# A change to a kernel

A Trainium2 kernel in Tile. Each change is traced through the code before it is run; then its result is given, and at the end why.

## The inputs

From the reference program:

~~~python
kernel_name = 'mk_adj_resnorm_d4_adj_64_5ce835'
~~~

The reference program's inputs, by name, type and shape:

~~~text
x: float32 [3327, 64]
adj: float32 [3327, 3327]
L0_gnn_t: float32 [1]
L1_gnn_att_W: float32 [128, 1]
L1_gnn_att_b: float32 [1]
L2_gnn_W: float32 [2, 128, 64]
L3_gnn_weight: float32 [64, 64]
L3_gnn_bias: float32 [64]
~~~

## The kernel

This version passes the check below. Parts that the changes do not touch are left out, as marked.

~~~python
from contextlib import ExitStack
import numpy as np
import concourse.bass as bass
import concourse.tile as tile
from concourse import mybir
from concourse.masks import make_identity
from concourse._compat import with_exitstack
F32 = mybir.dt.float32
BF16 = mybir.dt.bfloat16
I16 = mybir.dt.int16
I32 = mybir.dt.int32
AF = mybir.ActivationFunctionType
ALU = mybir.AluOpType
AX = mybir.AxisListType
PSUM = bass.MemoryType.PSUM
P = 128
N = 3327
NB = 26
NP = NB * P
D = 64
CW = 416
HALF = NP // 2
NBH = NB // 2
def slot(jb):
    return 2 * (jb % NBH) + jb // NBH
CPH = HALF // CW
QW = NP // 4
CPQ = QW // CW
EARLY = 4
LATE = 2
UNDER_WAY = 4
LN_EPS = 1e-5
MIN_NORM = 1e-15
ATANH_MAX = float(np.float32(1.0 - 1e-7))
MAX_NORM = 1.0 - 0.004
MIN_DIST2 = 1e-7
MAX_EXP = 43.0
NEAR_VAR = 0.05
MIN_VAR = 1e-6
LOG_NORM = float(np.arctanh(np.float64(ATANH_MAX)))
CUBIC_LEAD = -0.4082944518361063
CUBIC_ROOT = -1.39229596292
CUBIC_SHIFT = 0.0453813261445
CUBIC_REST = 1.75705840270866
NEIGH = 100
GROUP = 3
LEAD = 3
AHEAD = 3
STEP = float(2**7)
# ... lines 50 to 61 left out
):
    nc = tc.nc
    const = ctx.enter_context(tc.tile_pool(name="const", bufs=1))
    small = ctx.enter_context(tc.tile_pool(name="small", bufs=2))
    xpool = ctx.enter_context(tc.tile_pool(name="xpool", bufs=2))
    early = ctx.enter_context(tc.tile_pool(name="early", bufs=1))
    x0 = xpool.tile([P, NB, D], F32, tag="x", name="x0")
# ... lines 69 to 72 left out
    ident = const.tile([P, P], F32, name="ident")
    make_identity(nc, ident)
    lj = const.tile([P, NB, D], F32, name="lj")
# ... lines 76 to 81 left out
    ones = const.tile([P, 1], F32, name="ones")
    nc.vector.memset(ones, 1.0)
    attw_dg = const.tile([P, 4], F32, name="attw_dg")
    nc.vector.memset(attw_dg, 0.0)
    attb_sb = const.tile([P, 1], F32, name="attb_sb")
# ... lines 87 to 93 left out
    warm = const.tile([P, 1], F32, name="warm_r")
    nc.scalar.activation(warm, ones, AF.Sqrt)
    w2_dg = const.tile([P, 4, P], F32, name="w2_dg")
    w3_dg = const.tile([P, P], F32, name="w3_dg")
    b3_sb = const.tile([P, 1], F32, name="b3_sb")
# ... lines 99 to 101 left out
    attw_sb = const.tile([D, 2], F32, name="attw_sb")
    with nc.allow_non_contiguous_dma(reason="two short columns"):
        for h in range(2):
            rows = slice(h * D, (h + 1) * D)
            nc.scalar.dma_start(
                w2_dg[rows, :, rows], w2.rearrange("k (t p) d -> p (k t) d", p=D)
            )
            nc.scalar.dma_start(w3_dg[rows, rows], w3)
        nc.scalar.dma_start(b3_sb[:D, :], b3.rearrange("(d o) -> d o", o=1))
        nc.scalar.dma_start(attw_sb, att_w.rearrange("(t d) o -> d (t o)", d=D))
    real = const.tile([P, NB], F32, name="real")
# ... lines 113 to 117 left out
    tri_f = const.tile([P, P], F32, name="tri_f")
# ... lines 119 to 127 left out
    center = const.tile([P, P], F32, name="center")
    nc.vector.memset(center, 0.0)
    for h in range(2):
        rows = slice(h * D, (h + 1) * D)
        nc.vector.memset(center[rows, rows], -1.0 / D)
    nc.vector.tensor_tensor(center, center, ident, ALU.add)
    center2 = const.tile([P, D], F32, name="center2")
    nc.vector.tensor_tensor(center2, center[:, :D], center[:, D:], ALU.add)
    all_m = const.tile([P, P], F32, name="all_m")
    nc.vector.tensor_copy(all_m, ident)
    for h in range(2):
        rows, last = slice(h * D, (h + 1) * D), slice((h + 1) * D - 1, (h + 1) * D)
        nc.vector.tensor_scalar(all_m[rows, last], ident[rows, last], -1.0, None, ALU.add)
    tri = const.tile([P, P], BF16, name="tri")
    nc.vector.tensor_copy(tri, tri_f)
    rest = const.tile([P, P], BF16, name="rest")
    nc.vector.tensor_scalar(rest, tri_f, -1.0, -STEP, ALU.mult, ALU.add)
    def block(pool, jb, **kw):
        at = pool.tile([P, NP], F32, **kw)
        nc.sync.dma_start(at, adjT[jb * P : (jb + 1) * P, :])
        return at
    kept = {jb: block(early, jb, name=f"kept_{jb}") for jb in range(NB - EARLY, NB)}
    def bc(v, width=D):
        return v.unsqueeze(2).to_broadcast([P, NB, width])
    def stat(tag):
        return small.tile([P, NB], F32, tag=tag, name=tag)
    def dot(nat, a, b, tag):
        prod = nat.tile([P, NB, D], F32, tag="prod", name=f"prod_{tag}")
        if a is b:
            nc.scalar.activation(prod, a, AF.Square)
        else:
            nc.vector.tensor_tensor(prod, a, b, ALU.mult)
        r = stat(tag)
        nc.vector.tensor_reduce(r, prod, axis=AX.X, op=ALU.add)
        return r
    def rsqrt(v, tag, w=NB):
        r0 = stat(f"{tag}_r0")[:, :w]
        nc.scalar.activation(r0, v, AF.Sqrt)
        nc.vector.reciprocal(r0, r0)
        t = stat(f"{tag}_t")[:, :w]
        nc.vector.tensor_tensor(t, v, r0, ALU.mult)
        nc.vector.tensor_tensor(t, t, r0, ALU.mult)
        nc.vector.tensor_scalar(t, t, -0.5, 1.5, ALU.mult, ALU.add)
        r = stat(f"{tag}_r")[:, :w]
        nc.vector.tensor_tensor(r, r0, t, ALU.mult)
        return r
    def layernorm(nat, h, xn):
        mean = stat("ln_mean")
        nc.vector.tensor_reduce(mean, h, axis=AX.X, op=ALU.add)
        nc.vector.tensor_scalar(mean, mean, 1.0 / D, None, ALU.mult)
        nc.vector.tensor_tensor(h, h, bc(mean), ALU.subtract)
        var = dot(nat, h, h, "ln_var")
        nc.vector.tensor_scalar(var, var, 1.0 / D, LN_EPS, ALU.mult, ALU.add)
        nc.vector.tensor_tensor(xn, h, bc(rsqrt(var, "ln")), ALU.mult)
    def to_columns(ps, src, width, dst, name):
        for g in range(0, NB, 4):
            n = min(4, NB - g)
            pt = ps.tile([P, 4 * P], F32, tag="pt", name=f"pt_{name}_{g}")
            for c in range(n):
                nc.tensor.transpose(pt[:width, c * P : (c + 1) * P], src[:, slot(g + c), :], ident)
            copy = nc.vector.tensor_copy if (g // 4) % 2 else nc.scalar.copy
            copy(dst[:width, g * P : (g + n) * P], pt[:width, : n * P])
    def by_half(v):
        return v.rearrange("p (n h) d -> p n h d", h=2)
    def stack_columns(ps, src, dst, name):
        pairs = by_half(src)
        for g in range(0, NBH, 4):
            n = min(4, NBH - g)
            pt = ps.tile([P, 4 * P], F32, tag="pt", name=f"pt_{name}_{g}")
# ... lines 197 to 204 left out
    def to_rows(ps, src, width, name):
        per = 512 // width
        for g, n in ((0, 7), (7, 6), (13, 7), (20, 6)):
            pt = ps.tile([P, per, width], F32, tag="pr", name=f"pr_{name}_{g}")
            for c in range(n):
                nc.tensor.transpose(
                    pt[:, c, :], src[:width, (g + c) * P : (g + c + 1) * P], ident[:width, :width]
                )
            yield g, n, pt[:, :n, :]
    @with_exitstack
    def layers(ctx, x2, kept, ready, ahead_ctx, strm):
        nat = ctx.enter_context(tc.tile_pool(name="nat", bufs=1))
        cols = ctx.enter_context(tc.tile_pool(name="cols", bufs=2))
        l3m = ctx.enter_context(tc.tile_pool(name="l3m", bufs=AHEAD + 3))
# ... lines 219 to 222 left out
        def to_stack(ps, src, dst, g, n, copy, name):
            pt = ps.tile([P, 4 * P], F32, tag="pt", name=f"pt_{name}_{g}")
            for c in range(n):
                nc.tensor.transpose(
                    pt[:, c * P : (c + 1) * P],
                    by_half(src)[:, g + c].rearrange("p h d -> p (h d)"), ident,
                )
            copy(dst[:, g * P : (g + n) * P], pt[:, : n * P])
        def node_products(ps, hT, w, g, n, name):
            pt = ps.tile([P, 4, 2, D], F32, tag="pn", name=f"pn_{name}_{g}")
            for c in range(n):
                nc.tensor.matmul(
                    pt[:, c].rearrange("p h d -> p (h d)"),
                    hT[:, (g + c) * P : (g + c + 1) * P], w, start=True, stop=True,
                )
            return pt[:, :n]
        x3 = xpool.tile([P, NB, D], F32, tag="x", name="x3")
        hT = cols.tile([P, HALF], F32, tag="hT", name="hT_0")
        with tc.tile_pool(name="l2p", bufs=2, space=PSUM) as l2p, tc.tile_pool(
            name="l2a", bufs=CPH, space=PSUM
        ) as l2a:
            for g, n in groups:
                to_stack(l2p, x2, hT, g, n, nc.scalar.copy, "x2")
            for k in range(2):
                hw = nat.tile([P, NB, D], F32, tag="hw", name=f"hw_{k}")
                nxt = cols.tile([P, HALF], F32, tag="hT", name=f"hT_{k + 1}")
                acc = [l2a.tile([P, CW], F32, tag="acc", name=f"acc2_{k}_{c}") for c in range(CPH)]
# ... lines 250 to 256 left out
                warm = small.tile([P, 1], F32, tag="warm", name=f"warm_{k}")
                nc.scalar.activation(warm, ones, AF.Tanh)
                def add(c, jb, at, last):
                    for h in range(2):
                        o = h * HALF + c * CW
                        nc.tensor.matmul(
                            acc[c][h * D : (h + 1) * D, :], hw[:, slot(jb), :], at[:, o : o + CW],
                            start=False, stop=last,
                        )
# ... lines 266 to 286 left out
        def masks(q):
            if q >= len(steps):
                return
            h, jb = steps[q]
            half = slice(h * HALF, (h + 1) * HALF)
            if jb in kept:
                at = kept[jb][:, half]
            else:
                at = l3w.tile([P, HALF], F32, tag="ah", bufs=4, name=f"ah_{h}_{jb}")
                nc.sync.dma_start(at, adjT[jb * P : (jb + 1) * P, half])
            mask[q] = l3m.tile([P, HALF], BF16, tag="mask", name=f"mask_{h}_{jb}")
            nc.vector.tensor_scalar(mask[q], at, 0.0, None, ALU.not_equal)
        def count(c, mat, q, start):
            for e in range(2):
                of = slice((2 * c + e) * CW, (2 * c + e + 1) * CW)
                nc.tensor.matmul(
                    cnt[c][:, e, :], mat, mask[q][:, of], start=start,
                    stop=(mat is tri), skip_group_check=True,
                )
        def read(q):
# ... lines 307 to 309 left out
            for c in range(2):
                w = l3w.tile(
# ... lines 312 to 318 left out
        def advance(c, q):
            if q + 1 >= len(steps):
                return
            first = steps[q + 1][1] == NB - 1
            if not first:
                count(c, rest, q, False)
            count(c, tri, q + 1, first)
        def rsqrt_of(v, w):
            nc.vector.tensor_scalar(v, v, 1.0 / D, LN_EPS, ALU.mult, ALU.add)
            return rsqrt(v, "ln", w)
        def spread(v, n):
            return v.unsqueeze(2).to_broadcast([P, n, D])
# ... lines 331 to 333 left out
        kept = {jb: at for jb, at in kept.items() if jb >= NB - EARLY}
        l3n = ctx.enter_context(tc.tile_pool(name="l3n", bufs=1, reuse_waits="tile"))
        hid = l3n.tile([P, NB, D], F32, name="hid")
        sq = l3n.tile([P, NB, D], F32, name="sq")
        var = stat("l_var")
        xT = cols.tile([P, HALF], F32, tag="hT", name="xT_3")
        s12 = l3n.tile([P, NB, 2, D], BF16, name="s12")
        s3 = l3n.tile([P, NB, D], BF16, name="s3")
        rr = nat.tile([P, NB, D], F32, tag="hw", name="rr")
        l3w = ctx.enter_context(tc.tile_pool(name="l3w", bufs=2, reuse_waits="tile"))
        l3c = ctx.enter_context(
            tc.tile_pool(name="l3c", bufs=1, space=PSUM, reuse_waits="tile")
        )
        cnt = [l3c.tile([P, 2, 512], F32, name=f"cnt_{c}")[:, :, :CW] for c in range(2)]
        with tc.tile_pool(name="l3t", bufs=4, space=PSUM, reuse_waits="tile") as l3t:
            def ps(name):
                return l3t.tile([P, 4 * P], F32, tag="ps", name=name)
# ... lines 351 to 363 left out
            def scaled(part):
                sl = slice(2 * part[-1][0], 2 * (part[0][0] + part[0][1]))
                r = rsqrt_of(var[:, sl], sl.stop - sl.start)
                for g, n in part:
                    s = slice(2 * g, 2 * (g + n))
                    o = s.start - sl.start
                    nc.vector.tensor_tensor(
                        x3[:, s], hid[:, s], spread(r[:, o : o + 2 * n], 2 * n), ALU.mult
                    )
            def turned(g, n, copy):
                pt = ps(f"pt_x3_{g}")
                for c in range(n):
                    nc.tensor.transpose(
                        pt[:, c * P : (c + 1) * P],
                        by_half(x3)[:, g + c].rearrange("p h d -> p (h d)"), ident,
                    )
                copy(xT[:, g * P : (g + n) * P], pt[:, : n * P])
# ... lines 381 to 393 left out
            def counts(q):
                read(q)
                for c in range(2):
                    advance(c, q)
# ... lines 398 to 415 left out
        l3a = ctx.enter_context(
            tc.tile_pool(name="l3a", bufs=2, space=PSUM, reuse_waits="tile")
        )
        acc, later = {}, []
        def acc_tile(name):
            return l3a.tile([P, 2, 512], F32, tag="acc", name=name)
        def products(q, c):
            h, jb = steps[q]
            first, last = jb == NB - 1, jb == 0
            if first:
                acc[h, c] = acc_tile(f"acc3_{h}_{c}")[:, :, :CW]
            def high(q, c):
                for e in range(2):
                    nc.tensor.matmul(
                        acc[h, c][:, e, :], s12[:, slot(jb)].rearrange("p t d -> p (t d)"),
                        ws[q, c][:, e, :], start=first, stop=last,
                    )
            later.append((q, c))
            if not last:
                high(q, c)
            if c and (len(later) == 2 * GROUP or last):
                for ql, cl in later:
                    for e in range(2):
                        nc.tensor.matmul(
                            acc[h, cl][e * D : (e + 1) * D, e, :], s3[:, slot(steps[ql][1]), :],
                            ws[ql, cl][:, e, :], start=False, stop=False,
                        )
                later.clear()
                if last:
                    high(q, 0)
                    high(q, 1)
        def sums_out(h):
            accT = cols.tile([P, HALF], F32, tag="hT", name=f"accT_{h}")
            to = [
                accT[:, 2 * c * CW : 2 * (c + 1) * CW].rearrange("p (e k) -> p e k", e=2)
                for c in range(2)
            ]
            nc.scalar.activation(to[0], acc[h, 0], AF.Identity, bias=b3_sb)
            nc.vector.tensor_scalar(to[1], acc[h, 1], b3_sb, None, ALU.add)
            return accT
        def half_out(h, accT):
# ... lines 457 to 463 left out
            v = small.tile([P, NBH], F32, tag="v_out", name=f"v_out_{h}")
# ... lines 465 to 505 left out
        for _ in half_out(1, sums_out(1)):
            pass
    with tc.tile_pool(name="l1", bufs=1) as l1:
        def l1_stat(name):
            return l1.tile([P, NB], F32, name=name)
        aa, g1, ga, xn, rxn, gs, gs2, gk, lpn = (
            l1_stat(name) for name in ("aa", "g1", "ga", "xn", "rxn", "gs", "gs2", "gk", "lpn")
        )
        s, gas, dl, al, xf, lf, rb = (
            l1_stat(name) for name in ("s", "gas", "dl", "al", "xf", "lf", "rb")
        )
        vq = l1.tile([P, 2, NB], F32, name="vq")
        r2 = l1.tile([P, 2, NB], F32, name="r2")
        flag = l1.tile([1, 1], I32, name="flag")
        xc = xpool.tile([P, NB, D], F32, tag="x", name="xc")
        vec, sca = nc.vector.tensor_tensor, nc.vector.tensor_scalar
        stt = nc.vector.scalar_tensor_tensor
        with tc.tile_pool(name="l1a", bufs=1) as l1a, tc.tile_pool(
            name="l1ap", bufs=1, space=PSUM
        ) as l1ap:
            v = l1a.tile([P, NB], F32, name="v")
            sums = l1a.tile([P, NB], F32, name="sums")
            sq = l1a.tile([P, NB, D], F32, name="sq_c")
            cT = l1a.tile([P, HALF], F32, name="cT")
# ... lines 530 to 532 left out
            for h in halves:
# ... lines 534 to 537 left out
                nc.scalar.activation(sq[:, h, :], xc[:, h, :], AF.Square)
                nc.gpsimd.tensor_tensor(
                    lj[:, h, : D - 1], xc[:, h, : D - 1],
                    xc[:, h, D - 1 : D].to_broadcast([P, NBH, D - 1]), ALU.subtract,
                )
            for h in halves:
# ... lines 544 to 548 left out
            lows = small.tile([P, 1], F32, tag="lows", name="lows")
            nc.vector.tensor_reduce(lows, low, axis=AX.X, op=ALU.add)
            root = l1a.tile([P, 2, NB], F32, name="root")
            nc.scalar.activation(root, vq, AF.Sqrt)
            pr = l1ap.tile([P, NBH, 2, 2], F32, name="pr")
            turned = []
            for i, g in enumerate(range(0, NBH, 4)):
                n = min(4, NBH - g)
                pt = l1ap.tile([P, 4 * P], F32, tag="pt", bufs=4, name=f"pt_c_{g}")
                for k in range(n):
                    nc.tensor.transpose(
                        pt[:, k * P : (k + 1) * P],
                        by_half(xc)[:, g + k].rearrange("p h d -> p (h d)"), ident,
                    )
                turned.append((g, n, pt))
                if i == 1:
                    n_low = l1ap.tile([1, 1], F32, name="n_low")
                    nc.tensor.matmul(n_low, lows, ones, start=True, stop=True)
            for g, n, pt in turned:
                nc.scalar.copy(cT[:, g * P : (g + n) * P], pt[:, : n * P])
                for k in range(g, g + n):
                    nc.tensor.matmul(
                        pr[:, k].rearrange("p h t -> p (h t)"), cT[:, k * P : (k + 1) * P],
                        attw_dg, start=True, stop=True,
                    )
            nc.scalar.activation(warm, ones, AF.Sigmoid)
            nc.vector.reciprocal(root, root)
            t = l1a.tile([P, 2, NB], F32, name="t")
# ... lines 577 to 580 left out
            sca(s, r2[:, 1], -0.45, None, ALU.mult)
# ... lines 582 to 585 left out
            prs = pr.rearrange("p n h t -> p (n h) t")
            stt(lf, prs[:, :, 0], -0.5 * LOG_NORM, r2[:, 0], op0=ALU.mult, op1=ALU.mult)
            stt(rb, prs[:, :, 1], -0.5 * LOG_NORM, r2[:, 0], op0=ALU.mult, op1=ALU.mult)
            sca(rb, rb, attb_sb, None, ALU.add)
        in_order.close()
        def near_sphere(mT):
            with tc.tile_pool(name="n1", bufs=1) as n1, tc.tile_pool(
                name="n1w", bufs=2
            ) as n1w, tc.tile_pool(name="n1c", bufs=1, space=PSUM) as n1c, tc.tile_pool(
                name="n1q", bufs=3, space=PSUM
            ) as n1q:
                ljT = n1.tile([P, NP], F32, name="ljT")
                ri = mT.rearrange("p (n d) -> p n d", d=D)
                riT = n1.tile([P, HALF], F32, name="riT")
                lb = n1.tile([P, NP], F32, name="lb")
                xv = n1.tile([P, NB, D], F32, name="xv")
                inv_s = stat("inv_s")
                lbh = lb.rearrange("p (h k) -> p h k", h=2)
                TW = [P, 2, CW]
                order = range(NB - 1, -1, -1)
                def load(cp, jb):
                    of = slice(cp * 2 * CW, (cp + 1) * 2 * CW)
                    if jb in kept:
                        return kept[jb].rearrange("p (h k) -> p h k", h=2)[:, :, of]
                    at = n1w.tile([P, 2, 2 * CW], F32, tag="at", bufs=4, name=f"at1_{cp}_{jb}")
                    rows = adjT[jb * P : (jb + 1) * P, :].rearrange("p (h k) -> p h k", h=2)
                    nc.sync.dma_start(at, rows[:, :, of])
                    return at
                tiles = [(cp, jb, ci) for cp in range(2) for jb in order for ci in range(2)]
                us, pqs, a_s, accs = {}, {}, {}, {}
                def attention(pair):
                    if pair >= len(tiles) // 2:
                        return
                    cp, jb, _ = tiles[2 * pair]
                    at, sl = load(cp, jb), slot(jb)
                    sg = n1w.tile([P, 2, 2 * CW], F32, tag="sg", name=f"sg_{pair}")
                    nc.scalar.activation(
                        sg, lbh[:, :, cp * 2 * CW : (cp + 1) * 2 * CW], AF.Sigmoid,
                        bias=rb[:, sl : sl + 1],
                    )
                    for ci in range(2):
                        of = slice(ci * CW, (ci + 1) * CW)
                        u = n1w.tile(TW, F32, tag="u", bufs=4, name=f"u_{pair}_{ci}")
                        nc.gpsimd.tensor_tensor(u, sg[:, :, of], at[:, :, of], ALU.mult)
                        us[2 * pair + ci] = u
                def products(t):
                    if t >= len(tiles):
                        return
                    cp, jb, ci = tiles[t]
                    ch = 2 * cp + ci
                    pq = n1q.tile([P, 2, 512], F32, tag="pq", name=f"pq_{t}")[:, :, :CW]
                    for h in range(2):
                        rows = slice(h * D, (h + 1) * D)
                        nc.tensor.matmul(
                            pq[:, h, :], ljT[rows, jb * P : (jb + 1) * P],
                            riT[rows, ch * CW : (ch + 1) * CW], start=True, stop=True,
                        )
                    pqs[t] = pq
                def linear(t):
                    if t >= len(tiles):
                        return
                    one = slice(slot(tiles[t][1]), slot(tiles[t][1]) + 1)
                    a_s[t] = n1w.tile(TW, F32, tag="a", bufs=3, name=f"a_{t}")
                    stt(a_s[t], pqs[t], dl[:, one], us.pop(t), op0=ALU.add, op1=ALU.mult)
                    nc.scalar.activation(
                        pqs[t], pqs[t], AF.Square, bias=al[:, one], scale=gas[:, one]
                    )
                def gather(t, extra=()):
                    cp, jb, ci = tiles[t]
                    w = n1w.tile(TW, F32, tag="v", name=f"v_{t}")
                    stt(w, pqs.pop(t), CUBIC_REST, a_s.pop(t), op0=ALU.add, op1=ALU.mult)
                    copies = prepare(f"t{t}", extra) if extra else []
                    if not extra:
                        products(t + 3)
                    if jb == order[0]:
                        accs[cp, ci] = n1c.tile(
                            [P, CW], F32, tag=f"acc{ci}", name=f"acc1_{cp}_{ci}"
                        )
                    for h in range(2):
                        nc.tensor.matmul(
                            accs[cp, ci][h * D : (h + 1) * D, :], xv[:, slot(jb), :], w[:, h, :],
                            start=(jb == order[0]), stop=(jb == order[-1]),
                        )
                    if extra:
                        products(t + 3)
                    for copy in copies:
                        copy()
                    if jb == order[-1]:
                        ch = 2 * cp + ci
                        copy = nc.vector.tensor_copy if ci else nc.scalar.copy
                        copy(mT[:, ch * CW : (ch + 1) * CW], accs[cp, ci])
                def left(pt, b, n):
                    for k in range(n):
                        sl = slot(b + k)
                        nc.tensor.matmul(
                            pt[:, k * P : (k + 1) * P], lf[:, sl : sl + 1].to_broadcast([P, P]),
                            ident, start=True, stop=True,
                        )
                    return lb[:, b * P : (b + n) * P], pt[:, : n * P]
                def right(pt, b, n):
                    for k in range(n):
                        for h in range(2):
                            nc.tensor.matmul(
                                pt[h * D : (h + 1) * D, k * P : (k + 1) * P],
                                lj[:, slot(b + k), :], ident, start=True, stop=True,
                            )
                    return ljT[:, b * P : (b + n) * P], pt[:, : n * P]
                def turn(pt, b, n):
                    for k in range(n):
                        nc.tensor.transpose(
                            pt[:, k * P : (k + 1) * P],
                            by_half(ri)[:, b + k].rearrange("p h d -> p (h d)"), ident,
                        )
                    return riT[:, b * P : (b + n) * P], pt[:, : n * P]
                def prepare(name, parts):
                    pt = n1q.tile([P, 2, 512], F32, tag="pq", name=f"prep_{name}")
                    copies = []
                    for k, (make, b, n) in enumerate(parts):
                        dst, src = make(pt[:, k], b, n)
                        copies.append(lambda to=nc.scalar.copy, dst=dst, src=src: to(dst, src))
                    return copies
                def rows_of_i(first, last, engine):
                    sl = slice(2 * first, 2 * last)
                    to = by_half(ri)[:, first:last].rearrange("p n h d -> p (n h) d")
                    engine.scalar_tensor_tensor(
                        to[:, :, : D - 1], xc[:, sl, : D - 1], -2.0,
                        gas[:, sl].unsqueeze(2).to_broadcast([P, sl.stop - sl.start, D - 1]),
                        op0=ALU.mult, op1=ALU.mult,
                    )
                later = {
# ... lines 716 to 724 left out
                ):
                    first = prepare("l0", ((left, 0, 4), (left, 13, 4)))
                    second = prepare("l1", ((left, 4, 3), (left, 17, 3)))
                    vec(gas, ga, s, ALU.mult)
                    stt(inv_s, vq[:, 1], -0.5 / 0.9, r2[:, 1], op0=ALU.mult, op1=ALU.mult)
                    nc.vector.tensor_copy(ri[:, :, D - 1], ga)
                    rows_of_i(0, 8, nc.vector)
                    stt(lj[:, :, D - 1], aa, 1.0, inv_s, op0=ALU.add, op1=ALU.mult)
                    first[0]()
                    second[0]()
                    first[1](nc.vector.tensor_copy)
                    second[1](nc.vector.tensor_copy)
                    third = prepare("r0", ((right, 22, 4), (turn, 0, 4)))
                    attention(0)
                    third[1](nc.vector.tensor_copy)
                    third[0]()
                    products(0)
                    fourth = prepare("r1", ((turn, 4, 4), (right, 18, 4)))
# ... lines 743 to 745 left out
                    fourth[0](nc.vector.tensor_copy)
                    products(1)
                    linear(0)
                    fourth[1]()
                    attention(1)
                    products(2)
                    stt(xf, gas, CUBIC_LEAD / -256.0, gas, op0=ALU.mult, op1=ALU.mult)
                    vec(xv, xc, bc(xf), ALU.mult)
                    vec(xv[:, :, D - 1], lj[:, :, D - 1], xf, ALU.mult)
                    for t in range(len(tiles)):
                        linear(t + 1)
                        gather(t, later.get(t, ()))
                        if t % 2 == 0:
                            attention(t // 2 + 2)
                        if t == 2:
                            rows_of_i(8, NBH, nc.vector)
                        if t == 40:
                            nc.vector.tensor_scalar(gs, g1, MIN_NORM, -256.0, ALU.max, ALU.mult)
                            vec(gk, gs, ga, ALU.mult)
                            vec(gs2, gs, gs, ALU.mult)
                            stt(rxn, r2[:, 0], -0.5, inv_s, op0=ALU.mult, op1=ALU.mult)
                            vec(xn, aa, rxn, ALU.mult)
        def near_end(mT, x2):
            with tc.tile_pool(name="l1e", bufs=1) as l1e, tc.tile_pool(
                name="l1m", bufs=4, space=PSUM
            ) as l1m, tc.tile_pool(name="l1t", bufs=1, space=PSUM) as l1t:
                groups = [(g, min(4, NBH - g)) for g in range(0, NBH, 4)]
                pms = []
                tt = l1t.tile([P, NBH, 2], F32, name="tt")
                prod = l1e.tile([P, NB, D], F32, name="prod_xm")
                sqm = l1e.tile([P, NB, D], F32, name="prod_mm")
                for g, n in groups:
                    pm = l1m.tile([P, 4, 2, D], F32, tag="pm", name=f"pm_{g}")
# ... lines 779 to 793 left out
                def st(tag):
                    return l1e.tile([P, NB], F32, name=f"e_{tag}")
                def of(op, a, b, tag):
                    r = st(tag)
                    vec(r, a, b, op)
                    return r
                def lin(a, scale, shift, tag, op=ALU.add):
                    r = st(tag)
                    sca(r, a, scale, shift, mul, op)
                    return r
# ... lines 804 to 839 left out
                vec(al, al, dn, mul)
                def norm2(al, be, tag):
                    r = of(mul, al, p, f"{tag}_r")
                    bea = of(mul, be, aa, f"{tag}_b")
                    stt(r, r, 2.0, bea, op0=mul, op1=add)
                    vec(r, r, be, mul)
                    t = of(mul, al, al, f"{tag}_t")
                    vec(t, t, q, mul)
                    vec(r, r, t, add)
                    return r
# ... lines 850 to 862 left out
                bx = l1e.tile([P, NB, D], F32, name="bx")
                for (g, n), pm in zip(groups, pms):
                    sl = slice(2 * g, 2 * (g + n))
                    def one(v):
                        return v[:, sl].unsqueeze(2).to_broadcast([P, 2 * n, D])
# ... lines 868 to 870 left out
        def any_norm(m, x1):
            vec(x1, xc, bc(s), ALU.mult)
            with tc.tile_pool(name="g0", bufs=1) as g0:
# ... lines 874 to 877 left out
            nc.vector.tensor_copy(rxn, rsqrt(xn2, "xn"))
# ... lines 879 to 893 left out
            with tc.tile_pool(name="g1", bufs=1) as gp:
                wl_neg = gp.tile([D, P], F32, name="wl_neg")
                nc.vector.memset(wl_neg, -1.0)
                sca(wl_neg, wl_neg, attw_sb[:, 0:1], None, ALU.mult)
                mT = gp.tile([D + 1, NP], F32, name="mTg")
                xv = gp.tile([P, NB, D + 1], F32, name="xvg")
                nrb = gp.tile([P, NB], F32, name="nrb")
                xrT = gp.tile([D + 2, NP], F32, name="xrT")
                xdT = gp.tile([D + 2, NP], F32, name="xdT")
                xeT = gp.tile([D + 2, NP], F32, name="xeT")
                lneg = gp.tile([P, NP], F32, name="lneg")
                a3 = aa.unsqueeze(2)
                with tc.tile_pool(name="g1a", bufs=1) as ga_, tc.tile_pool(
                    name="g1ap", bufs=2, space=PSUM
                ) as gap:
                    for k, (scale, dst) in enumerate(((1.0, xrT), (-2.0, xdT), (-2.0, xeT))):
                        aug = ga_.tile([P, NB, D + 2], F32, tag="aug", bufs=1, name=f"aug{k}")
# ... lines 911 to 917 left out
                    xtan = ga_.tile([P, NB, D], F32, name="xtan")
                    nc.vector.tensor_tensor(xtan, x1, bc(lpn), ALU.mult)
                    xtT = ga_.tile([D, NP], F32, name="xtT")
                    to_columns(gap, xtan, D, xtT, "xt")
                    for c in range(NP // CW):
                        pl = gap.tile([P, CW], F32, tag="pl", name=f"plg_{c}")
# ... lines 924 to 927 left out
                    pr = gap.tile([P, NB], F32, tag="prj", name="prj")
# ... lines 929 to 934 left out
                with tc.tile_pool(name="g1w", bufs=1) as gw, tc.tile_pool(
                    name="g1acc", bufs=1, space=PSUM
                ) as gacc, tc.tile_pool(name="g1p", bufs=2, space=PSUM) as gpp:
                    for q in range(NP // CW):
                        of = slice(q * CW, (q + 1) * CW)
                        acc = gacc.tile([D + 1, CW], F32, tag="acc", name=f"accg_{q}")
                        for jb in range(NB):
                            k = f"{q}_{jb}"
                            at = gw.tile([P, CW], F32, tag="at", bufs=2, name=f"atg_{k}")
                            nc.sync.dma_start(at, adjT[jb * P : (jb + 1) * P, of])
                            den = gpp.tile([P, CW], F32, tag="den", name=f"den_{k}")
                            dist = gpp.tile([P, CW], F32, tag="dist", name=f"dist_{k}")
# ... lines 947 to 949 left out
                            sg = gw.tile([P, CW], F32, tag="sg", name=f"sgg_{k}")
# ... lines 951 to 959 left out
                            dm = gw.tile([P, CW], F32, tag="dm", name=f"dm_{k}")
# ... lines 961 to 963 left out
                            pq = gw.tile([P, CW], F32, tag="pq", name=f"pqg_{k}")
                            stt(pq, dist, MIN_DIST2, dm, op0=ALU.max, op1=ALU.mult)
                            y0 = gw.tile([P, CW], F32, tag="y0", name=f"y0_{k}")
                            act(y0, pq, AF.Ln)
                            act(y0, y0, AF.Exp, scale=-0.5)
                            z = gw.tile([P, CW], F32, tag="z", name=f"z_{k}")
# ... lines 970 to 972 left out
                            st = gw.tile([P, CW], F32, tag="st", name=f"st_{k}")
# ... lines 974 to 977 left out
                            lp = gw.tile([P, CW], F32, tag="lp", name=f"lp_{k}")
# ... lines 979 to 982 left out
                            v = gw.tile([P, CW], F32, tag="v", name=f"vg_{k}")
# ... lines 984 to 988 left out
                with tc.tile_pool(name="g1t", bufs=2, space=PSUM) as gt:
# ... lines 990 to 992 left out
        def any_end(m, x1, x2):
            with tc.tile_pool(name="l1e", bufs=1) as l1e:
# ... lines 995 to 1000 left out
                u = l1e.tile([P, NB, D], F32, name="u")
                tmp = l1e.tile([P, NB, D], F32, name="tmp")
# ... lines 1003 to 1036 left out
        def blocks_ahead(arm):
            ahead_ctx = arm.enter_context(ExitStack())
            late = ahead_ctx.enter_context(
                tc.tile_pool(name="late", bufs=1, side="right", reuse_waits="tile")
            )
            strm = ahead_ctx.enter_context(
                tc.tile_pool(name="strm", bufs=UNDER_WAY, side="right", reuse_waits="tile")
# ... lines 1044 to 1051 left out
        with tc.If(n_below == 0) as norms:
            with ExitStack() as arm:
                x2 = xpool.tile([P, NB, D], F32, tag="x", name="x2")
                with tc.tile_pool(name="n1m", bufs=1) as n1m:
                    mT = n1m.tile([P, HALF], F32, name="mT")
# ... lines 1057 to 1060 left out
        with norms.Else():
            with ExitStack() as arm:
                x1 = xc
                x2 = xpool.tile([P, NB, D], F32, tag="x", name="x2_any")
                with tc.tile_pool(name="g1m", bufs=1) as g1m:
                    m = g1m.tile([P, NB, D + 1], F32, name="m")
# ... lines 1067 to 1070 left out
def kernel(x, adj, L0_gnn_t, L1_gnn_att_W, L1_gnn_att_b, L2_gnn_W, L3_gnn_weight, L3_gnn_bias):
# ... lines 1072 to 1075 left out
    adjT = np.zeros((NP, NP), np.float32)
# ... lines 1077 to 1087 left out
    args = [
        nc.dram_tensor(name, a.shape, mybir.dt.from_np(a.dtype), kind="ExternalInput").ap()
        for name, a in arrays.items()
    ]
    args.append(nc.dram_tensor("out_0", (N, D), F32, kind="ExternalOutput").ap())
# ... lines 1093 to 1097 left out
~~~

## The check

Each version is built for the chip and then run in the instruction-level simulator with its race detector on. The run must end, and the outputs must be finite and agree with the reference within bounds. A version can fail by a data race, a semaphore race, a deadlock, NaN or inf, wrong values, a read of memory that it has not written, or a refusal by the build. The simulator fills memory that was never written with NaN and refuses most reads of bytes that still belong to an earlier tile. Tile gives a tile its slot at its first write; tiles of one tag take their slots in the order in which the code first writes them, while other ready work may be reordered; a deadlock over slots is found when the kernel is built. The race detector takes semaphore waits and drains, with what follows from them, as order. Queue order serves between TensorE's matmuls and transposes, except in the row-tile case below; on another engine it does not order a compute instruction's write after an earlier compute instruction's read, whatever the distance. It also counts as data races, when nothing orders them, two engines on one PSUM bank and 32-partition quadrant, reads included; two matmuls from different row tiles of one tiling mode into one bank and quadrant; and two Pool instructions in which different Q7 cores both read or both write the same 16 partitions, the cores being counted from each operand's start partition. A wait on an engine's compute instruction covers its earlier compute instructions. Most reads of SBUF or PSUM bytes last written under another tensor's name are refused, padding included.

## Change 1, to the kernel above

~~~diff
--- before.py
+++ after.py
@@ -93,6 +93,10 @@
     nc.scalar.dma_start(attb_sb, att_b.partition_broadcast(P))
     warm = const.tile([P, 1], F32, name="warm_r")
     nc.scalar.activation(warm, ones, AF.Sqrt)
+    kept = {}
+    for jb in range(NB - 1, NB - EARLY - 1, -1):
+        kept[jb] = early.tile([P, NP], F32, name=f"kept_{jb}")
+        nc.scalar.dma_start(kept[jb], adjT[jb * P : (jb + 1) * P, :])
     w2_dg = const.tile([P, 4, P], F32, name="w2_dg")
     w3_dg = const.tile([P, P], F32, name="w3_dg")
     b3_sb = const.tile([P, 1], F32, name="b3_sb")
@@ -103,12 +107,12 @@
     with nc.allow_non_contiguous_dma(reason="two short columns"):
         for h in range(2):
             rows = slice(h * D, (h + 1) * D)
-            nc.scalar.dma_start(
+            nc.sync.dma_start(
                 w2_dg[rows, :, rows], w2.rearrange("k (t p) d -> p (k t) d", p=D)
             )
-            nc.scalar.dma_start(w3_dg[rows, rows], w3)
-        nc.scalar.dma_start(b3_sb[:D, :], b3.rearrange("(d o) -> d o", o=1))
-        nc.scalar.dma_start(attw_sb, att_w.rearrange("(t d) o -> d (t o)", d=D))
+            nc.sync.dma_start(w3_dg[rows, rows], w3)
+        nc.sync.dma_start(b3_sb[:D, :], b3.rearrange("(d o) -> d o", o=1))
+        nc.sync.dma_start(attw_sb, att_w.rearrange("(t d) o -> d (t o)", d=D))
     real = const.tile([P, NB], F32, name="real")
     nc.gpsimd.memset(real, 1.0)
     nc.gpsimd.affine_select(
@@ -146,7 +150,6 @@
         at = pool.tile([P, NP], F32, **kw)
         nc.sync.dma_start(at, adjT[jb * P : (jb + 1) * P, :])
         return at
-    kept = {jb: block(early, jb, name=f"kept_{jb}") for jb in range(NB - EARLY, NB)}
     def bc(v, width=D):
         return v.unsqueeze(2).to_broadcast([P, NB, width])
     def stat(tag):
@@ -511,8 +514,8 @@
         aa, g1, ga, xn, rxn, gs, gs2, gk, lpn = (
             l1_stat(name) for name in ("aa", "g1", "ga", "xn", "rxn", "gs", "gs2", "gk", "lpn")
         )
-        s, gas, dl, al, xf, lf, rb = (
-            l1_stat(name) for name in ("s", "gas", "dl", "al", "xf", "lf", "rb")
+        s, inv_s, gas, dl, al, xf, lf, rb = (
+            l1_stat(name) for name in ("s", "inv_s", "gas", "dl", "al", "xf", "lf", "rb")
         )
         vq = l1.tile([P, 2, NB], F32, name="vq")
         r2 = l1.tile([P, 2, NB], F32, name="r2")
@@ -526,7 +529,11 @@
             v = l1a.tile([P, NB], F32, name="v")
             sums = l1a.tile([P, NB], F32, name="sums")
             sq = l1a.tile([P, NB, D], F32, name="sq_c")
-            cT = l1a.tile([P, HALF], F32, name="cT")
+            xT = l1a.tile([P, HALF], F32, name="xT_0")
+            pw = l1ap.tile([P, 4], F32, name="pw")
+            nc.tensor.matmul(pw, center, attw_dg, start=True, stop=True)
+            attw_c = l1a.tile([P, 4], F32, name="attw_c")
+            nc.vector.tensor_copy(attw_c, pw)
             halves = (slice(0, None, 2), slice(1, None, 2))
             for h in halves:
                 nc.vector.tensor_reduce(sums[:, h], x0[:, h, :], axis=AX.X, op=ALU.add)
@@ -535,10 +542,9 @@
                     xc[:, h, :], sums[:, h].unsqueeze(2).to_broadcast([P, NBH, D]), -1.0 / D,
                     x0[:, h, :], op0=ALU.mult, op1=ALU.add,
                 )
-                nc.scalar.activation(sq[:, h, :], xc[:, h, :], AF.Square)
                 nc.gpsimd.tensor_tensor(
-                    lj[:, h, : D - 1], xc[:, h, : D - 1],
-                    xc[:, h, D - 1 : D].to_broadcast([P, NBH, D - 1]), ALU.subtract,
+                    lj[:, h, : D - 1], x0[:, h, : D - 1],
+                    x0[:, h, D - 1 : D].to_broadcast([P, NBH, D - 1]), ALU.subtract,
                 )
             for h in halves:
                 nc.vector.tensor_reduce(v[:, h], sq[:, h, :], axis=AX.X, op=ALU.add)
@@ -549,28 +555,30 @@
             lows = small.tile([P, 1], F32, tag="lows", name="lows")
             nc.vector.tensor_reduce(lows, low, axis=AX.X, op=ALU.add)
             root = l1a.tile([P, 2, NB], F32, name="root")
-            nc.scalar.activation(root, vq, AF.Sqrt)
             pr = l1ap.tile([P, NBH, 2, 2], F32, name="pr")
             turned = []
             for i, g in enumerate(range(0, NBH, 4)):
                 n = min(4, NBH - g)
-                pt = l1ap.tile([P, 4 * P], F32, tag="pt", bufs=4, name=f"pt_c_{g}")
+                pt = l1ap.tile([P, 4 * P], F32, tag="pt", bufs=4, name=f"pt_x_{g}")
                 for k in range(n):
                     nc.tensor.transpose(
                         pt[:, k * P : (k + 1) * P],
-                        by_half(xc)[:, g + k].rearrange("p h d -> p (h d)"), ident,
+                        by_half(x0)[:, g + k].rearrange("p h d -> p (h d)"), ident,
                     )
-                turned.append((g, n, pt))
-                if i == 1:
-                    n_low = l1ap.tile([1, 1], F32, name="n_low")
+                nc.scalar.copy(xT[:, g * P : (g + n) * P], pt[:, : n * P])
+                if i < 2:
+                    nc.scalar.activation(sq[:, halves[i], :], xc[:, halves[i], :], AF.Square)
+                turned.append((g, n))
+            n_low = l1ap.tile([1, 1], F32, name="n_low")
+            for i, (g, n) in enumerate(turned):
+                if i == 3:
                     nc.tensor.matmul(n_low, lows, ones, start=True, stop=True)
-            for g, n, pt in turned:
-                nc.scalar.copy(cT[:, g * P : (g + n) * P], pt[:, : n * P])
                 for k in range(g, g + n):
                     nc.tensor.matmul(
-                        pr[:, k].rearrange("p h t -> p (h t)"), cT[:, k * P : (k + 1) * P],
-                        attw_dg, start=True, stop=True,
+                        pr[:, k].rearrange("p h t -> p (h t)"), xT[:, k * P : (k + 1) * P],
+                        attw_c, start=True, stop=True,
                     )
+            nc.scalar.activation(root, vq, AF.Sqrt)
             nc.scalar.activation(warm, ones, AF.Sigmoid)
             nc.vector.reciprocal(root, root)
             t = l1a.tile([P, 2, NB], F32, name="t")
@@ -578,15 +586,15 @@
             nc.vector.tensor_copy(flag, n_low)
             vec(t, t, root, ALU.mult)
             stt(r2, t, -3.0, root, op0=ALU.add, op1=ALU.mult)
+            prs = pr.rearrange("p n h t -> p (n h) t")
+            stt(lf, prs[:, :, 0], -0.5 * LOG_NORM, r2[:, 0], op0=ALU.mult, op1=ALU.mult)
+            stt(rb, prs[:, :, 1], -0.5 * LOG_NORM, r2[:, 0], op0=ALU.mult, op1=ALU.mult)
+            sca(rb, rb, attb_sb, None, ALU.add)
             sca(s, r2[:, 1], -0.45, None, ALU.mult)
             vec(aa, v, s, ALU.mult)
             vec(aa, aa, s, ALU.mult)
             sca(g1, aa, -1.0, 1.0, ALU.mult, ALU.add)
             nc.vector.reciprocal(ga, g1)
-            prs = pr.rearrange("p n h t -> p (n h) t")
-            stt(lf, prs[:, :, 0], -0.5 * LOG_NORM, r2[:, 0], op0=ALU.mult, op1=ALU.mult)
-            stt(rb, prs[:, :, 1], -0.5 * LOG_NORM, r2[:, 0], op0=ALU.mult, op1=ALU.mult)
-            sca(rb, rb, attb_sb, None, ALU.add)
         in_order.close()
         def near_sphere(mT):
             with tc.tile_pool(name="n1", bufs=1) as n1, tc.tile_pool(
@@ -599,7 +607,6 @@
                 riT = n1.tile([P, HALF], F32, name="riT")
                 lb = n1.tile([P, NP], F32, name="lb")
                 xv = n1.tile([P, NB, D], F32, name="xv")
-                inv_s = stat("inv_s")
                 lbh = lb.rearrange("p (h k) -> p h k", h=2)
                 TW = [P, 2, CW]
                 order = range(NB - 1, -1, -1)
@@ -619,15 +626,21 @@
                     cp, jb, _ = tiles[2 * pair]
                     at, sl = load(cp, jb), slot(jb)
                     sg = n1w.tile([P, 2, 2 * CW], F32, tag="sg", name=f"sg_{pair}")
-                    nc.scalar.activation(
-                        sg, lbh[:, :, cp * 2 * CW : (cp + 1) * 2 * CW], AF.Sigmoid,
-                        bias=rb[:, sl : sl + 1],
-                    )
-                    for ci in range(2):
-                        of = slice(ci * CW, (ci + 1) * CW)
+                    lbs = lbh[:, :, cp * 2 * CW : (cp + 1) * 2 * CW]
+                    def sigmoid(of):
+                        nc.scalar.activation(
+                            sg[:, :, of], lbs[:, :, of], AF.Sigmoid, bias=rb[:, sl : sl + 1]
+                        )
+                    chunks = (slice(0, CW), slice(CW, 2 * CW))
+                    if pair:
+                        sigmoid(slice(0, 2 * CW))
+                    for ci, of in enumerate(chunks):
+                        if not pair:
+                            sigmoid(of)
                         u = n1w.tile(TW, F32, tag="u", bufs=4, name=f"u_{pair}_{ci}")
                         nc.gpsimd.tensor_tensor(u, sg[:, :, of], at[:, :, of], ALU.mult)
                         us[2 * pair + ci] = u
+                        yield
                 def products(t):
                     if t >= len(tiles):
                         return
@@ -672,15 +685,17 @@
                         copy()
                     if jb == order[-1]:
                         ch = 2 * cp + ci
-                        copy = nc.vector.tensor_copy if ci else nc.scalar.copy
-                        copy(mT[:, ch * CW : (ch + 1) * CW], accs[cp, ci])
+                        to = nc.vector.tensor_copy if ci else nc.scalar.copy
+                        to(mT[:, ch * CW : (ch + 1) * CW], accs[cp, ci])
                 def left(pt, b, n):
                     for k in range(n):
                         sl = slot(b + k)
-                        nc.tensor.matmul(
-                            pt[:, k * P : (k + 1) * P], lf[:, sl : sl + 1].to_broadcast([P, P]),
-                            ident, start=True, stop=True,
-                        )
+                        for h in range(2):
+                            nc.tensor.matmul(
+                                pt[h * D : (h + 1) * D, k * P : (k + 1) * P],
+                                lf[:, sl : sl + 1].to_broadcast([P, D]), ident,
+                                start=True, stop=True,
+                            )
                     return lb[:, b * P : (b + n) * P], pt[:, : n * P]
                 def right(pt, b, n):
                     for k in range(n):
@@ -704,14 +719,22 @@
                         dst, src = make(pt[:, k], b, n)
                         copies.append(lambda to=nc.scalar.copy, dst=dst, src=src: to(dst, src))
                     return copies
-                def rows_of_i(first, last, engine):
+                def rows_of_i(first, last):
                     sl = slice(2 * first, 2 * last)
-                    to = by_half(ri)[:, first:last].rearrange("p n h d -> p (n h) d")
-                    engine.scalar_tensor_tensor(
-                        to[:, :, : D - 1], xc[:, sl, : D - 1], -2.0,
+                    stt(
+                        ri[:, sl, : D - 1], xc[:, sl, : D - 1], -2.0,
                         gas[:, sl].unsqueeze(2).to_broadcast([P, sl.stop - sl.start, D - 1]),
                         op0=ALU.mult, op1=ALU.mult,
                     )
+                def rows_of_sums(jb):
+                    sl = slot(jb)
+                    nc.scalar.activation(
+                        xv[:, sl, : D - 1], xc[:, sl, : D - 1], AF.Copy, scale=xf[:, sl : sl + 1]
+                    )
+                def bank(which, make, b, n):
+                    pt = n1c.tile([P, 4 * P], F32, tag=f"acc{which}", name=f"prep_{make.__name__}_{b}")
+                    dst, src = make(pt, b, n)
+                    return lambda to=nc.scalar.copy: to(dst, src)
                 later = {
                     1: ((right, 14, 4), (right, 10, 4)),
                     7: ((right, 6, 4), (right, 2, 4)),
@@ -723,48 +746,48 @@
                 with tc.manual_schedule(
                     engines={mybir.EngineType.PE, mybir.EngineType.Activation, mybir.EngineType.DVE}
                 ):
-                    first = prepare("l0", ((left, 0, 4), (left, 13, 4)))
-                    second = prepare("l1", ((left, 4, 3), (left, 17, 3)))
+                    copy = nc.vector.tensor_copy
+                    first, second = bank(0, left, 0, 4), bank(1, left, 13, 4)
+                    third = prepare("r0", ((right, 22, 4),))
                     vec(gas, ga, s, ALU.mult)
                     stt(inv_s, vq[:, 1], -0.5 / 0.9, r2[:, 1], op0=ALU.mult, op1=ALU.mult)
+                    stt(lj[:, :, D - 1], aa, 1.0, inv_s, op0=ALU.add, op1=ALU.mult)
+                    stt(xf, gas, CUBIC_LEAD / -256.0, gas, op0=ALU.mult, op1=ALU.mult)
                     nc.vector.tensor_copy(ri[:, :, D - 1], ga)
-                    rows_of_i(0, 8, nc.vector)
-                    stt(lj[:, :, D - 1], aa, 1.0, inv_s, op0=ALU.add, op1=ALU.mult)
-                    first[0]()
-                    second[0]()
-                    first[1](nc.vector.tensor_copy)
-                    second[1](nc.vector.tensor_copy)
-                    third = prepare("r0", ((right, 22, 4), (turn, 0, 4)))
-                    attention(0)
-                    third[1](nc.vector.tensor_copy)
-                    third[0]()
-                    products(0)
-                    fourth = prepare("r1", ((turn, 4, 4), (right, 18, 4)))
+                    rows_of_i(0, 4)
+                    first()
+                    second()
+                    start = attention(0)
+                    next(start)
+                    fourth = prepare("t0", ((turn, 0, 4),))
+                    fifth = prepare("l1", ((left, 4, 3), (left, 17, 3)))
+                    rows_of_i(4, NBH)
                     sca(dl, g1, CUBIC_ROOT, -1.0, ALU.mult, ALU.add)
                     vec(dl, dl, inv_s, ALU.mult)
                     sca(al, ga, -1.0, CUBIC_SHIFT, ALU.mult, ALU.add)
-                    fourth[0](nc.vector.tensor_copy)
+                    vec(xv[:, :, D - 1], lj[:, :, D - 1], xf, ALU.mult)
+                    third[0](copy)
+                    fourth[0](copy)
+                    for jb in range(NB - 1, NB - 7, -1):
+                        rows_of_sums(jb)
+                    products(0)
+                    sixth, seventh = bank(0, turn, 4, 4), bank(1, right, 18, 4)
+                    fifth[0]()
+                    fifth[1](copy)
+                    next(start)
+                    sixth(copy)
                     products(1)
+                    products(2)
+                    list(attention(1))
                     linear(0)
-                    fourth[1]()
-                    attention(1)
-                    products(2)
-                    stt(xf, gas, CUBIC_LEAD / -256.0, gas, op0=ALU.mult, op1=ALU.mult)
-                    vec(xv, xc, bc(xf), ALU.mult)
-                    vec(xv[:, :, D - 1], lj[:, :, D - 1], xf, ALU.mult)
+                    seventh()
                     for t in range(len(tiles)):
                         linear(t + 1)
                         gather(t, later.get(t, ()))
                         if t % 2 == 0:
-                            attention(t // 2 + 2)
-                        if t == 2:
-                            rows_of_i(8, NBH, nc.vector)
-                        if t == 40:
-                            nc.vector.tensor_scalar(gs, g1, MIN_NORM, -256.0, ALU.max, ALU.mult)
-                            vec(gk, gs, ga, ALU.mult)
-                            vec(gs2, gs, gs, ALU.mult)
-                            stt(rxn, r2[:, 0], -0.5, inv_s, op0=ALU.mult, op1=ALU.mult)
-                            vec(xn, aa, rxn, ALU.mult)
+                            list(attention(t // 2 + 2))
+                            if NB - 7 - t // 2 >= 0:
+                                rows_of_sums(NB - 7 - t // 2)
         def near_end(mT, x2):
             with tc.tile_pool(name="l1e", bufs=1) as l1e, tc.tile_pool(
                 name="l1m", bufs=4, space=PSUM
@@ -791,6 +814,11 @@
                     nc.scalar.activation(by_half(sqm)[:, g : g + n], pm[:, :n], AF.Square)
                     pms.append(pm)
                 mul, add, sub = ALU.mult, ALU.add, ALU.subtract
+                nc.vector.tensor_scalar(gs, g1, MIN_NORM, -256.0, ALU.max, ALU.mult)
+                vec(gk, gs, ga, mul)
+                vec(gs2, gs, gs, mul)
+                stt(rxn, r2[:, 0], -0.5, inv_s, op0=mul, op1=mul)
+                vec(xn, aa, rxn, mul)
                 def st(tag):
                     return l1e.tile([P, NB], F32, name=f"e_{tag}")
                 def of(op, a, b, tag):
~~~

### Trace

1. The hunks, in order.
- `kept` loads move up: four [128, 3328] fp32 tiles in `early`, issued from `nc.scalar`, jb = 25 down to 22.
- Weight DMAs (`w2_dg`, `w3_dg`, `b3_sb`, `attw_sb`) go from `nc.scalar` to `nc.sync`.
- The old `kept` line is removed.
- `inv_s` becomes an `l1` tile.
- `cT` is renamed `xT`; new PSUM tile `pw` in `l1ap`, new `attw_c`.
- The `Square` into `sq` leaves the first `halves` loop; `lj` is formed from `x0`.
- `Sqrt` into `root` moves down; the transposes read `x0`; the `Square` into `sq` sits inside the transpose loop; `n_low` moves; the `pr` matmuls use `attw_c`.
- `lf` and `rb` move above `s`.
- `stat("inv_s")` is removed.
- `attention` becomes a generator, with the sigmoid split for pair 0.
- `copy` is renamed `to`; `left` writes two 64-partition halves.
- `rows_of_i` writes `ri[:, sl]`; new `rows_of_sums` and `bank` (tags `acc0`, `acc1` of `n1c`).
- The prologue is reordered; `xv` is written one block at a time; the `t == 40` block is removed.
- `near_end` takes over `gs`, `gk`, `gs2`, `rxn`, `xn`.

2. DMAs. All moved transfers are fp32 to fp32 copies. The Trainium skill, "DMA: Bandwidth & Descriptors", ties only cast and accumulate to GpSimd and treats SP and ACT alike as HWDGE issuers, so both moves are legal. The loop `range(25, 21, -1)` gives keys 25, 24, 23, 22, the same set as `range(22, 26)`. Completion is not FIFO per queue, but every reader of `kept[jb]` depends on that tile's own write, which Tile turns into a wait.

3. Who writes `sq` in `l1a`, and when? The tile is `sq = l1a.tile([P, NB, D], F32, name="sq_c")`, 26 × 64 × 4 = 6656 bytes a partition. In the passing version the first loop holds `nc.scalar.activation(sq[:, h, :], xc[:, h, :], AF.Square)`, and the second loop reads it. The diff deletes that line. The first loop now holds the reduce into `sums`, the write of `xc` and the GpSimd write of `lj`; one line between the reduce and the `xc` write is not printed. The second loop is untouched context: `nc.vector.tensor_reduce(v[:, h], sq[:, h, :], axis=AX.X, op=ALU.add)`, for h = even slots, then odd slots.

4. The new writer is `if i < 2: nc.scalar.activation(sq[:, halves[i], :], ...)`, inside `for i, g in enumerate(range(0, NBH, 4))`, which stands below `root = l1a.tile(...)`. Traced order is therefore: reduce of even slots (read), reduce of odd slots (read), `lows`, then at i = 0 the write of even slots, at i = 1 the write of odd slots. Does anything pull the write ahead? Tile derives its dependencies from the access history in traced order. The reduce has no earlier writer of `sq_c` to wait for, and the later `Square` is a write after that read, so the edge points the wrong way. No printed line writes `sq` before the reduce, and the deleted line was the writer the passing version relied on. The reduce reads 13 × 64 elements a partition that `sq_c` has never held.

5. How does that read end? Tile gives a slot at a tile's first write, and here the first access is a read. The printed lines do not show whether the builder rejects a tile whose first access is a read. In the simulator the bytes are either fresh or belong to another name. `l1a` opens early: no pool has been closed before it in the printed lines, so the bytes are probably fresh and hold NaN. The check lists a read of unwritten memory as a failure of its own. If the read were let through, `v` would be NaN, then `aa = v * s * s`, `g1`, `ga` and `gas`. The first event is the read itself.

6. PSUM in `l1ap`. Tags: `pw` 1 bank, `pr` 13 × 2 × 2 × 4 = 208 bytes, 1 bank, `pt` 4 banks, `n_low` 1 bank: 7 of 8. `pw` is written by one `start=True` matmul with lhsT `center` [128, 128] and rhs `attw_dg` [128, 4], output [128, 4]; VectorE copies it to SBUF, a legal PSUM read. `center` is symmetric and block diagonal, so xT·(center·W) equals the centred x times W. For `lj`, x0[d] − x0[63] equals xc[d] − xc[63] since the mean cancels. Both rewrites keep the values up to rounding.

7. PSUM in `near_sphere`. `acc0` and `acc1` grow from 416 × 4 = 1664 bytes to 512 × 4 = 2048, one bank each as before; `pq` is 3 × 2 banks; total 8. Slots of `pq` by first write: `prep_r0`, `prep_t0`, `prep_l1` fill three. `products(0)` needs the slot of `prep_r0`, freed by `third[0](copy)` above it. `products(1)` takes that of `prep_t0`, freed by `fourth[0](copy)`; `products(2)` that of `prep_l1`, freed by `fifth[0]()` and `fifth[1](copy)`. `sixth` and `seventh` reuse the acc slots after `first()` and `second()`; `sixth(copy)` and `seventh()` stand before `gather(0)` claims `acc0`. `prep_r0` reads `lj[:, :, D - 1]` for `right`, yet `third = prepare("r0", ...)` is traced before `stt(lj[:, :, D - 1], aa, 1.0, inv_s, ...)`. In the passing version that write came first. Column 63 of `lj` is excluded from the GpSimd write, and lines 76 to 81 after the `lj` tile are left out, so at best blocks 22 to 25 get a stale column. This is a second read before its write, met later than step 4.

8. `lb` and `riT` coverage. The first sigmoid of pair 0 reads columns 0–415 and 1664–2079: blocks 0–3 (0–511) and 13–16 (1664–2175) cover them. The second reads up to 831 and 2495: blocks 4–6 reach 895, blocks 17–19 reach 2559, copied before the second `next(start)`. `products(0)` reads `riT` 0–415, from `turn, 0, 4`; `products(1)` reads 416–831, after `sixth(copy)`. The two halves in `left` are column tiles with K = 128, writing disjoint partitions, which the Trainium skill, "PSUM — Partial Sum Buffer", allows in one bank.

9. `xv`. The prologue writes jb 25 to 20. At even t the loop writes jb = 19 − t/2, ending at jb 0 for t = 38; `gather(t)` reads jb = 25 − t//2, six blocks behind, and column 63 is written earlier from `xf`. `inv_s` in `l1` outlives `near_sphere`, so the reads in `near_end` are covered. The bodies of `near_end`, `any_norm` and `any_end` are partly left out.

10. Weighing. The reduce of `sq[:, h, :]` before any `Square` is certain on every schedule and lies ahead of the branch, so it ranks first. The early read of `lj` column 63 comes second. The forecast is a failure by a read of never-written memory, with NaN or a build refusal as the less likely forms of the same fault.

Verdict before the run: it reads memory that it has not written, or goes out of bounds (chance of passing: 2 in 100).

### Result

The version read memory that it had not written, or went out of bounds.

~~~text
RuntimeError: Attempt to read data for sbuf tensor sq_c_165 (id: 51) accessed memory that's uninitialized
~~~

## Trying a fix

Steps 3 to 5 found this fault: the message's sq_c_165 (id: 51) is the tile `sq`, named `sq_c`, reduced before either `Square`. The transpose loop, its `Square` lines inside, must precede the reduce. Step 7's early read of `lj` is mended too.

~~~diff
--- before.py
+++ after.py
@@ -547,14 +547,4 @@
                     x0[:, h, D - 1 : D].to_broadcast([P, NBH, D - 1]), ALU.subtract,
                 )
-            for h in halves:
-                nc.vector.tensor_reduce(v[:, h], sq[:, h, :], axis=AX.X, op=ALU.add)
-            sca(vq[:, 1], v, 0.81 / D, LN_EPS, ALU.mult, ALU.add)
-            sca(vq[:, 0], v, MIN_VAR, None, ALU.max)
-            low = stat("low")
-            stt(low, v, NEAR_VAR, real, op0=ALU.is_lt, op1=ALU.mult)
-            lows = small.tile([P, 1], F32, tag="lows", name="lows")
-            nc.vector.tensor_reduce(lows, low, axis=AX.X, op=ALU.add)
-            root = l1a.tile([P, 2, NB], F32, name="root")
-            pr = l1ap.tile([P, NBH, 2, 2], F32, name="pr")
             turned = []
             for i, g in enumerate(range(0, NBH, 4)):
@@ -570,4 +560,14 @@
                     nc.scalar.activation(sq[:, halves[i], :], xc[:, halves[i], :], AF.Square)
                 turned.append((g, n))
+            for h in halves:
+                nc.vector.tensor_reduce(v[:, h], sq[:, h, :], axis=AX.X, op=ALU.add)
+            sca(vq[:, 1], v, 0.81 / D, LN_EPS, ALU.mult, ALU.add)
+            sca(vq[:, 0], v, MIN_VAR, None, ALU.max)
+            low = stat("low")
+            stt(low, v, NEAR_VAR, real, op0=ALU.is_lt, op1=ALU.mult)
+            lows = small.tile([P, 1], F32, tag="lows", name="lows")
+            nc.vector.tensor_reduce(lows, low, axis=AX.X, op=ALU.add)
+            root = l1a.tile([P, 2, NB], F32, name="root")
+            pr = l1ap.tile([P, NBH, 2, 2], F32, name="pr")
             n_low = l1ap.tile([1, 1], F32, name="n_low")
             for i, (g, n) in enumerate(turned):
@@ -749,8 +749,8 @@
                     copy = nc.vector.tensor_copy
                     first, second = bank(0, left, 0, 4), bank(1, left, 13, 4)
-                    third = prepare("r0", ((right, 22, 4),))
                     vec(gas, ga, s, ALU.mult)
                     stt(inv_s, vq[:, 1], -0.5 / 0.9, r2[:, 1], op0=ALU.mult, op1=ALU.mult)
                     stt(lj[:, :, D - 1], aa, 1.0, inv_s, op0=ALU.add, op1=ALU.mult)
+                    third = prepare("r0", ((right, 22, 4),))
                     stt(xf, gas, CUBIC_LEAD / -256.0, gas, op0=ALU.mult, op1=ALU.mult)
                     nc.vector.tensor_copy(ri[:, :, D - 1], ga)
~~~

Both `Square` writes now precede both reduces, and column 63 of `lj` is written before `prep_r0` reads it. The moved loop needs only `x0`, `xc`, `ident` and `xT`; its four `pt` tiles fit the four slots, and the `pq` order of `prep_r0`, `prep_t0`, `prep_l1` is unchanged. The remaining risk is a second fault in the reordered prologue or in left-out lines of `near_end`, which the first run never reached. Chance of passing: 83 in 100.

The patched version passed the check.

The run confirms that the read of `sq` is cured and that nothing it hid, the early read of `lj` column 63 aside, fails the check; the patched version was not run on a chip. The `Square` lines stay inside the transpose loop, where change 1 put them, and the first `right` matmuls now stand below the write of column 63 of `lj`. No run tested that last hunk alone. "needs only `x0`, `xc`, `ident` and `xT`" is false: the moved loop also uses `sq`, `pt` and `halves`.

## Why change 1 failed

Tile takes dependencies in the order the code is written, so a reader traced above its writer has nothing to wait for; the check refuses a read of unwritten memory such as this reduce's. Before the change, the `Square` in an earlier loop protected the reduce. A chip would be harmed too (not run): `v` would sum stale SBUF bytes and pass them to `aa` and `vq`, and through `low`, `lows` and `n_low` to `flag`.

The trace in hindsight. Step 4 decided it, by setting the reduce before the `Square` in traced order.

Step 3 is false in "The first loop now holds the reduce into `sums`, the write of `xc` and the GpSimd write": a printed `for h in halves:` stands between them, so the `sums` reduce has its own loop and the `sq` reduce is in the third loop. The deleted `Square` was thus in the second loop, not in the first, as steps 1 and 3 have it. The finding is unaffected.

Step 5 guessed that the bytes were fresh; "uninitialized" confirms it, and the build accepted a tile whose first access is a read. Step 7's second fault rested partly on left-out lines after the `lj` tile; the patched version removes that early read, and whether it fails alone is not run.

Step 9's "`gather(t)` reads jb = 25 − t//2" holds only for t below 52. The second pass starts again at jb = 25, when every block of `xv` has been written, so the coverage stands.

To carry over. When a change moves a write or a read of a tile, list every reader that needs the written value and confirm that each still stands below that write in code order, since Tile makes no reader wait for a write that stands below it.
